# A change to a kernel

A Trainium2 kernel in raw Bass. Each change is traced through the code before it is run; then its result is given, and at the end why.

## The inputs

From the reference program:

~~~python
kernel_name = 'mk_cond_resid_d2_seqx_r8_5a005d'
~~~

The reference program's inputs, by name, type and shape:

~~~text
x: float32 [16, 128, 256]
cond_2048: float32 [16, 256]
L0_cond_W_ih: float32 [256, 768]
L0_cond_W_hh: float32 [256, 768]
L0_cond_b_ih: float32 [768]
L0_cond_b_hh: float32 [768]
L1_cond_ada_w: float32 [256, 1536]
L1_cond_ada_b: float32 [1536]
L1_cond_qkv_w: float32 [256, 6144]
L1_cond_qkv_b: float32 [6144]
L1_cond_out_w: float32 [2048, 256]
L1_cond_out_b: float32 [256]
L1_cond_ffn_w1: float32 [256, 1024]
L1_cond_ffn_b1: float32 [1024]
L1_cond_ffn_w2: float32 [1024, 256]
L1_cond_ffn_b2: float32 [256]
~~~

## The kernel

This version passes the check below. Parts that the changes do not touch are left out, as marked.

~~~python
import concourse.bass as bass
from concourse import mybir
from contextlib import ExitStack
import math
P = 128
B, T, D = 16, 128, 256
KD = D // P
GATES = 3 * D
GM = GATES // P
H, DH = 16, 128
INNER = H * DH
MLP = 4 * D
FM = MLP // P
ADA = 6 * D // P
QUAD = 4
NG = B // QUAD
N = QUAD * T
BS = 8
NBL = T // BS
GB = KD * B
assert BS * B == P
EPS = 1e-6
SCALE = DH ** -0.5
WCOLS = (3 * INNER * KD + H * D + KD * MLP + FM * D)
PB = 4
# ... lines 26 to 34 stand in the diff
B1 = BO + KD
B2 = B1 + FM
NB = B2 + KD
SH1, SC1, G1, SH2, SC2, G2 = (i * KD for i in range(6))
def build(nc, x, cols_in, gate_rows, W_ih, W_hh, ada_a, ada_r, ada_b, weights, out):
    f32, f16 = mybir.dt.float32, mybir.dt.float16
    ALU, ACT, AX = mybir.AluOpType, mybir.ActivationFunctionType, mybir.AxisListType
    ctx = ExitStack()
    with ctx:
        def sb(name, shape, dt=f32, scope=ctx):
            return scope.enter_context(nc.sbuf_tensor(name, shape, dt))
        def sem(name):
            return ctx.enter_context(nc.semaphore(name))
        ident = sb("ident", [P, P])
# ... lines 49 to 51 left out
        ada = sb("ada", [P, ADA, B])
        gbo = sb("gbo", [P, KD, B])
# ... lines 54 to 56 left out
        y_hi = sb("y_hi", [P, KD, B, T], f16)
        y_lo = sb("y_lo", [P, KD, B, T], f16)
# ... lines 59 to 96 left out
        xr2 = sb("xr2", [P, KD, B, T])
# ... lines 98 to 105 left out
        nat0 = sb("nat0", [P, QUAD, D])
        xn = sb("xn", [P, QUAD, D])
        yf = sb("yf", [P, QUAD, KD, T])
        qT_hi = sb("qT_hi", [P, N], f16)
        qT_lo = sb("qT_lo", [P, N], f16)
        kT_hi = sb("kT_hi", [P, N], f16)
        kT_lo = sb("kT_lo", [P, N], f16)
        v_hi = sb("v_hi", [P, 2, N], f16)
# ... lines 114 to 121 stand in the diff
        nmx = sb("nmx", [P, QUAD])
        den = sb("den", [P, QUAD])
        rden = sb("rden", [P, QUAD])
        gated = sb("gated", [P, KD, QUAD, T])
        hf = sb("hf", [P, 2, N])
        hid_hi = sb("hid_hi", [P, 2, N], f16)
        hid_lo = sb("hid_lo", [P, 2, N], f16)
        yT = sb("yT", [P, NG, QUAD, KD, T])
        bank = [ctx.enter_context(nc.psum_tensor(f"bank{i}", [P, 512], f32)) for i in range(8)]
        bT = small[:, 0:NB]
# ... lines 132 to 134 left out
        AT_O = KD * 3 * INNER
        AT_1 = AT_O + H * D
        AT_2 = AT_1 + KD * MLP
        wq_hi, wq_lo = (w[:, 0:AT_O].rearrange("p (k c) -> p k c", k=KD) for w in (w_hi, w_lo))
        wo_hi, wo_lo = (w[:, AT_O:AT_1] for w in (w_hi, w_lo))
        w1_hi, w1_lo = (w[:, AT_1:AT_2].rearrange("p (k c) -> p k c", k=KD) for w in (w_hi, w_lo))
        w2_hi, w2_lo = (w[:, AT_2:WCOLS].rearrange("p (m c) -> p m c", m=FM) for w in (w_hi, w_lo))
# ... lines 142 to 158 left out
        (ln_in, ln_ag, ln_p, ln_nat, ln_T, ln_st, ln_ve, ln_rstd, ln_xn, ln_B, ln_y, ln_hi, ln_lo) = sems(
            "ln_in ln_ag ln_p ln_nat ln_T ln_st ln_ve ln_rstd ln_xn ln_B ln_y ln_hi ln_lo")
# ... lines 161 to 164 left out
        (f_up, f_gelu, f_hi, f_lo, f_down, rest_a, rest_ok, f_out) = sems(
            "f_up f_gelu f_hi f_lo f_down rest_a rest_ok f_out")
        y_out = sem("y_out")
        block = ctx.enter_context(nc.Block())
        halves = (slice(0, GATES // 2), slice(GATES // 2, GATES))
        r_bank, z_bank, n_bank = (bank[0], bank[3]), (bank[1], bank[6]), (bank[2], bank[7])
        r_cols, z_cols = ([ps[:, 0:BS * GB].rearrange("p (t j) -> p t j", t=BS) for ps in pair]
                          for pair in (r_bank, z_bank))
        n_cols = [ps[:, :].rearrange("p (t j s) -> p t j s", t=BS, s=2) for ps in n_bank]
        row_ps, back_ps = bank[5][:, 0:D], bank[5][:, D:2 * D].rearrange("p (k c) -> p k c", k=KD)
# ... lines 175 to 182 stand in the diff
                sp.dma_start(x32[:, n % 4, :, :], x[n, :, :, :]).then_inc(x_in[n % 4], 16)
            def load_pieces(r):
                sp.dma_start(stage[:, r % 2, :], weights[:, r * PB * PC:(r + 1) * PB * PC]).then_inc(stage_in[r % 2], 16)
            sp.dma_start(grow[:, :], gate_rows).then_inc(grow_in, 16)
            sp.dma_start(small[:, :], cols_in).then_inc(small_in, 16)
# ... lines 188 to 190 left out
            sp.dma_start(adaw[:, :, :], ada_a).then_inc(adaw_in, 16)
            sp.dma_start(adab[:, :], ada_b[0:2 * D].unsqueeze(0).broadcast_to([P, 2 * D])).then_inc(adaw_in, 16)
            for r in range(NBL - 1):
                if r > 0:
                    sp.wait_ge(piece_lo, r * PB)
                load_pieces(r + 1)
                if r + 3 < NBL:
                    if r > 0:
                        sp.wait_ge(xr_ok, 2 * r)
# ... lines 200 to 208 stand in the diff
            sp.wait_ge(y_out, 16 * (NG - 1 + QUAD))
        @block.gpsimd
        def _(pool):
            nc.gpsimd.memset(ident[:, :], 0.0).then_inc(ident0, 1)
            pool.wait_ge(ident0, 1)
            nc.gpsimd.affine_select(out=ident[:, :], in_=ident[:, :], compare_op=ALU.not_equal, fill=1.0, base=0,
                                    pattern=[[-1, P]], channel_multiplier=1).then_inc(ident_ok, 1)
            pool.wait_ge(ident_ok, 1)
            nc.gpsimd.tensor_copy(ident16[:, :], ident[:, :]).then_inc(const_ok, 1)
            nc.gpsimd.memset(nhalf[:, :], -0.5).then_inc(const_ok, 1)
            add, sub, gtt = ALU.add, ALU.subtract, nc.gpsimd.tensor_tensor
# ... lines 220 to 249 left out
            rows_rstd(NBL - 1)
            pool.wait_ge(lb_lo, NBL)
            for j in (NBL * PB - 2, NBL * PB - 1):
# ... lines 253 to 272 stand in the diff
                        by_block(gb2[:, k, quad].unsqueeze(2).broadcast_to([P, QUAD, T])), add).then_inc(rest_a, 1)
                pool.wait_ge(rest_a, g * KD + KD)
# ... lines 275 to 287 stand in the diff
        @block.tensor
        def _(pe):
            def product(ps, w, a, start, stop):
                mm = nc.tensor.matmul
                mm(ps, w[0], a[0], start=start, stop=False, skip_group_check=True)
                mm(ps, w[1], a[0], start=False, stop=False, skip_group_check=True)
                return mm(ps, w[0], a[1], start=False, stop=stop, skip_group_check=True)
# ... lines 295 to 394 left out
            def first_head(which, t, start):
                w = slice(which * H * DH, which * H * DH + DH)
                ps = bank[which][:, :].rearrange("p (j t) -> p j t", j=QUAD)[:, :, t]
                for k in range(KD):
                    mm = product(ps, (wq_hi[:, k, w], wq_lo[:, k, w]), (y_hi[:, k, 0:QUAD, t], y_lo[:, k, 0:QUAD, t]),
                                 start and k == 0, k == KD - 1)
                return mm
            before, last = slice(0, T - BS), slice(T - BS, T)
# ... lines 403 to 408 left out
            def norm_rows(g):
                pe.wait_ge(ln_in, g + 1)
                pe.wait_ge(ln_y, g)
                for i in range(QUAD * KD):
                    j, k = i // KD, i % KD
                    at = (j % 2 * KD + k) * P
                    mm = nc.tensor.transpose(bank[6 + j // 2][:, at:at + P], tin[:, j, k, :], ident[:, :])
                mm.then_inc(ln_T, 1)
            def norm_back(g):
                pe.wait_ge(ln_xn, g + 1)
                for i in range(QUAD * KD):
                    j, k = i // KD, i % KD
# ... lines 421 to 563 stand in the diff
            for full, w, landed in ((wih32, W_ih, wih_in), (whh32, W_hh, whh_in)):
                for k in range(KD):
                    act.dma_start(full[:, k, :], w[:, k, :]).then_inc(landed[k], 16)
            def x_high(n):
                act.wait_ge(x_in[n % 4], (n // 4 + 1) * 16)
                nc.scalar.activation(xb_hi[:, n % 2, :, :], x32[:, n % 4, :, :], copy).then_inc(xt_hi, 1)
            def y_high(n):
                act.wait_ge(lb_B, n + 1)
                nc.scalar.activation(y_hi[:, :, :, n * BS:(n + 1) * BS],
                                     back_ps.rearrange("p k (b t) -> p k b t", b=B), copy).then_inc(lb_hi, 1)
# ... lines 574 to 590 left out
            for r in range(NBL):
                for s in range(BS):
# ... lines 593 to 603 left out
                        x_high(r + 2)
                    elif s in (2, 4, 6, 7):
                        piece_high(r * PB + (2, 4, 6, 7).index(s))
# ... lines 607 to 702 stand in the diff
            copy = nc.vector.tensor_copy
            nc.vector.memset(zz[:, :, :], 0.0)
            nc.vector.memset(zr[:, :, :], 0.0).then_inc(zero_ok, 1)
            nc.vector.memset(gpair[:, :], 0.0).then_inc(gpair0, 1)
            def spread(src, n):
                return src.unsqueeze(2).broadcast_to([P, n, B])
            dve.wait_ge(grow_in, 16)
            copy(ghi[:, :], grow[:, :]).then_inc(ghi_ok, 1)
# ... lines 711 to 776 left out
            for r in range(NBL):
                for s in range(BS):
# ... lines 779 to 810 left out
                    elif r == NBL - 1 and s == 5:
                        modulation_sums()
                    elif r == NBL - 1 and s == 7:
                        modulation_gates()
# ... lines 815 to 827 stand in the diff
                tt(part[:, 1, :], even_mean, odd_mean, ALU.subtract).then_inc(ln_ag, 1)
                tt(part[:, 2, :], even_m2, odd_m2, ALU.add).then_inc(ln_ag, 1)
                dve.wait_ge(ln_ag, g * 6 + 3)
                ts(mean[:, :], part[:, 0, :], 0.5, None, ALU.mult).then_inc(ln_ag, 1)
                stt(msq[:, :], part[:, 1, :], 0.25, part[:, 1, :], ALU.mult, ALU.mult).then_inc(ln_ag, 1)
                ts(mvar[:, :], part[:, 2, :], 1.0 / D, EPS, ALU.mult, ALU.add).then_inc(ln_ag, 1)
                dve.wait_ge(ln_ag, g * 6 + 6)
                tt(veps[:, :], msq[:, :], mvar[:, :], ALU.add).then_inc(ln_ve, 1)
            def norm_scale(g):
                dve.wait_ge(ln_rstd, g + 1)
                for j in range(QUAD):
# ... lines 839 to 945 stand in the diff
    from concourse.bass_utils import run_bass_kernel_spmd as _run
    a = {name: _np.asarray(v) for name, v in inputs.items()}
# ... lines 948 to 982 left out
~~~

## The check

Each version is built for the chip and then run in the instruction-level simulator with its race detector on. The run must end, and the outputs must be finite and agree with the reference within bounds. A version can fail by a data race, a semaphore race, a deadlock, NaN or inf, wrong values, a read of memory that it has not written, or a refusal by the build. The simulator fills memory that was never written with NaN and refuses most reads of bytes that still belong to an earlier tile. The race detector takes semaphore waits and drains, with what follows from them, as order. Queue order serves between TensorE's matmuls and transposes, except in the row-tile case below; on another engine it does not order a compute instruction's write after an earlier compute instruction's read, whatever the distance. It also counts as data races, when nothing orders them, two engines on one PSUM bank and 32-partition quadrant, reads included; two matmuls from different row tiles of one tiling mode into one bank and quadrant; and two Pool instructions in which different Q7 cores both read or both write the same 16 partitions, the cores being counted from each operand's start partition. A wait on an engine's compute instruction covers its earlier compute instructions. Most reads of SBUF or PSUM bytes last written under another tensor's name are refused, padding included.

## Change 1, to the kernel above

~~~diff
--- before.py
+++ after.py
@@ -26,9 +26,13 @@
 PC = WCOLS // (NBL * PB)
 assert PC * PB * NBL == WCOLS
 GK = 32 + 2 * GM
-NORM_END = 12
+HEADS = NG * H
 LAG = 3
-EARLY = 2
+TILES = NG * FM
+HALF = N // 2
+ROWS_AT, BACK_AT = 13, 17
+FORWARD, BACK = {5: 0, 6: 1}, {9: 0, 10: 1}
+HIGH = {13: 0, 14: 1}
 BI, BH, BA, BQ = 0, GM, 2 * GM, 2 * GM + ADA
 BV = BQ + 2 * H
 BO = BQ + 3 * H
@@ -114,8 +118,8 @@
         v_lo = sb("v_lo", [P, 2, N], f16)
         pT_hi = sb("pT_hi", [P, N], f16)
         pT_lo = sb("pT_lo", [P, N], f16)
-        aT_hi = sb("aT_hi", [P, N], f16)
-        aT_lo = sb("aT_lo", [P, N], f16)
+        aT_hi = sb("aT_hi", [P, 2, N], f16)
+        aT_lo = sb("aT_lo", [P, 2, N], f16)
         prob = sb("prob", [P, QUAD, T])
         pn = sb("pn", [P, 2, QUAD, T])
         mx = sb("mx", [P, QUAD])
@@ -175,8 +179,6 @@
         xr_v = xr[:, :, :, :].rearrange("p k n (b t) -> p k b n t", b=B)
         def by_block(ap):
             return ap.rearrange("p j (n t) -> p j n t", t=BS)
-        def cols(at, n):
-            return slice(at, at + n) if isinstance(at, int) else bass.ds(at, n)
         @block.sync
         def _(sp):
             def load_x(n):
@@ -200,9 +202,9 @@
                     load_x(r + 3)
                 if r == 2:
                     sp.dma_start(adar[:, :, :], ada_r).then_inc(rest_in, 16)
-            with sp.Fori(0, NG - 1) as g:
+            for g in range(NG - 1):
                 sp.wait_ge(f_out, g * QUAD + QUAD)
-                sp.dma_start(out[:, cols(g, 1), :, :, :], yT[:, cols(g, 1), :, :, :]).then_inc(y_out, 16)
+                sp.dma_start(out[:, g, :, :, :], yT[:, g, :, :, :]).then_inc(y_out, 16)
             for j in range(QUAD):
                 sp.wait_ge(f_out, (NG - 1) * QUAD + j + 1)
                 sp.dma_start(out[:, NG - 1, j, :, :], yT[:, NG - 1, j, :, :]).then_inc(y_out, 16)
@@ -253,20 +255,20 @@
                 piece_low(j, T)
             def norm_in(g):
                 pool.wait_ge(o_res, g + 1)
-                if not (isinstance(g, int) and g == 0):
+                if g > 0:
                     pool.wait_ge(ln_T, g)
                 nc.gpsimd.tensor_copy(tin[:, :, :, :].rearrange("p j k t -> p k j t"),
-                                      xr2[:, :, cols(g * QUAD, QUAD), :]).then_inc(ln_in, 1)
+                                      xr2[:, :, g * QUAD:(g + 1) * QUAD, :]).then_inc(ln_in, 1)
             def norm_rstd(g):
                 pool.wait_ge(ln_ve, g + 1)
                 gtt(rstd[:, :], veps[:, :], nhalf[:, 0:QUAD], ALU.pow).then_inc(ln_rstd, 1)
             def norm_low(g):
-                pool.wait_ge(ln_hi, g + 1)
-                quad = cols(g * QUAD, QUAD)
+                pool.wait_ge(ln_hi, 2 * g + 2)
+                quad = slice(g * QUAD, (g + 1) * QUAD)
                 gtt(y_lo[:, :, quad, :].rearrange("p k j t -> p j k t"), yf[:, :, :, :],
                     y_hi[:, :, quad, :].rearrange("p k j t -> p j k t"), sub).then_inc(ln_lo, 1)
             def sum_rest(g):
-                quad = cols(g * QUAD, QUAD)
+                quad = slice(g * QUAD, (g + 1) * QUAD)
                 pool.wait_ge(o_res, g + 1)
                 for k in range(KD):
                     gtt(xr_v[:, k, quad, :, :], xr_v[:, k, quad, :, :],
@@ -275,13 +277,12 @@
                 for k in range(KD):
                     op = gtt(xr_v[:, k, quad, :, :], xr_v[:, k, quad, :, :], by_block(xr2[:, k, quad, :]), add)
                 op.then_inc(rest_ok, 1)
-            norm_in(0)
-            with pool.Fori(0, NG - 1) as g:
+            for g in range(NG - 1):
+                norm_in(g)
                 sum_rest(g)
-            with pool.Fori(0, NG - 1) as g:
                 norm_rstd(g)
-                norm_in(g + 1)
                 norm_low(g)
+            norm_in(NG - 1)
             norm_rstd(NG - 1)
             norm_low(NG - 1)
             sum_rest(NG - 1)
@@ -421,143 +422,157 @@
                     at = (j % 2 * KD + k) * P
                     mm = nc.tensor.transpose(bank[6 + j // 2][:, at:at + P], xn[:, j, k * P:(k + 1) * P], ident[:, :])
                 mm.then_inc(ln_B, 1)
-            def norm_pair(back, pair):
+            def norm_pair(g, back, pair):
                 if back:
-                    pe.wait_ge(ln_xn, 1)
+                    pe.wait_ge(ln_xn, g + 1)
                 else:
-                    pe.wait_ge(ln_in, 1)
+                    pe.wait_ge(ln_in, g + 1)
                 for i in range(2 * KD):
                     j, k = 2 * pair + i // KD, i % KD
                     src = xn[:, j, k * P:(k + 1) * P] if back else tin[:, j, k, :]
                     mm = nc.tensor.transpose(bank[4][:, i * P:(i + 1) * P], src, ident[:, :])
                 mm.then_inc(ln_B if back and pair else ln_T if pair else ln_p, 1)
-            def project_out(g, head, first, last):
-                pe.wait_ge(a_l, g * H + (head + 1))
+            def project_out(d):
+                g, head = d // H, d % H
+                pe.wait_ge(a_l, d + 1)
+                if g > 0 and head == 0:
+                    pe.wait_ge(o_gated, g)
                 for k in range(KD):
-                    w = cols(head * D + k * P, P)
-                    mm = product(bank[6 + k][:, :], (wo_hi[:, w], wo_lo[:, w]), (aT_hi[:, :], aT_lo[:, :]),
-                                 first, last)
-                if last:
+                    w = slice(head * D + k * P, head * D + (k + 1) * P)
+                    mm = product(bank[6 + k][:, :], (wo_hi[:, w], wo_lo[:, w]), (aT_hi[:, d % 2, :], aT_lo[:, d % 2, :]),
+                                 head == 0, head == H - 1)
+                if head == H - 1:
                     mm.then_inc(o_mm, 1)
-            def up(g, m):
-                first = isinstance(g, int) and g == 0
-                quad = cols(g * QUAD, QUAD)
+            def turn(d):
+                pe.wait_ge(s_pn, d + 1)
+                for j in range(QUAD):
+                    mm = nc.tensor.transpose(bank[4][:, j * T:(j + 1) * T], pn[:, d % 2, j, :], ident[:, :])
+                mm.then_inc(p_T, 1)
+            def tall(d, which, free, ready):
+                g, head = d // H, d % H
+                if d == 0:
+                    mm = first_head(which, last, False)
+                else:
+                    pe.wait_ge(free, d)
+                    w = slice((which * H + head) * DH, (which * H + head + 1) * DH)
+                    for k in range(KD):
+                        mm = product(bank[which][:, :], (wq_hi[:, k, w], wq_lo[:, k, w]),
+                                     (y_hi[:, k, g * QUAD:(g + 1) * QUAD, :], y_lo[:, k, g * QUAD:(g + 1) * QUAD, :]),
+                                     k == 0, k == KD - 1)
+                mm.then_inc(ready, 1)
+            def queries(d):
+                tall(d, 0, q_l, q_mm)
+            def keys(d):
+                tall(d, 1, k_l, k_mm)
+            def values(d):
+                g, head = d // H, d % H
+                if d > 0:
+                    pe.wait_ge(v_l, d)
+                w = slice((2 * H + head) * DH, (2 * H + head + 1) * DH)
+                for j in range(QUAD):
+                    for k in range(KD):
+                        mm = product(bank[2][:, j * DH:(j + 1) * DH],
+                                     (y_hi[:, k, g * QUAD + j, :], y_lo[:, k, g * QUAD + j, :]),
+                                     (wq_hi[:, k, w], wq_lo[:, k, w]), j == 0 and k == 0, k == KD - 1)
+                mm.then_inc(v_mm, 1)
+            def scores(d):
+                pe.wait_ge(q_l, d + 1)
+                pe.wait_ge(k_l, d + 1)
+                if d > 0:
+                    pe.wait_ge(s_exp, d)
+                for j in range(QUAD):
+                    c = slice(j * T, (j + 1) * T)
+                    mm = product(bank[3][:, c], (qT_hi[:, c], qT_lo[:, c]), (kT_hi[:, c], kT_lo[:, c]),
+                                 j == 0, True)
+                mm.then_inc(s_mm, 1)
+            def attend(d):
+                pe.wait_ge(p_l, d + 1)
+                for j in range(QUAD):
+                    c = slice(j * T, (j + 1) * T)
+                    mm = product(bank[5][:, c], (v_hi[:, d % 2, c], v_lo[:, d % 2, c]), (pT_hi[:, c], pT_lo[:, c]),
+                                 j == 0, True)
+                mm.then_inc(a_mm, 1)
+            def up(t):
+                g, m = t // FM, t % FM
+                quad = slice(g * QUAD, (g + 1) * QUAD)
                 if m == 0:
                     pe.wait_ge(ln_lo, g + 1)
-                if not (first and m < 2):
-                    pe.wait_ge(f_gelu, g * FM + (m - 1))
+                if t > 1:
+                    pe.wait_ge(f_gelu, t - 1)
                 w = slice(m * P, (m + 1) * P)
                 for k in range(KD):
                     mm = product(bank[m % 2][:, :], (w1_hi[:, k, w], w1_lo[:, k, w]),
                                  (y_hi[:, k, quad, :], y_lo[:, k, quad, :]), k == 0, k == KD - 1)
                 mm.then_inc(f_up, 1)
-            def down(g, m):
-                pe.wait_ge(f_lo, g * FM + (m + 1))
-                if m == 0 and not (isinstance(g, int) and g == 0):
-                    pe.wait_ge(f_out, g * QUAD)
+            def down(t):
+                g, m = t // FM, t % FM
+                pe.wait_ge(f_lo, t + 1)
+                if m == 0 and g > 1:
+                    pe.wait_ge(f_out, (g - 1) * QUAD)
                 for k in range(KD):
-                    w, a = slice(k * P, (k + 1) * P), m % 2
-                    mm = product(bank[2 + k][:, :], (w2_hi[:, m, w], w2_lo[:, m, w]),
-                                 (hid_hi[:, a, :], hid_lo[:, a, :]), m == 0, m == FM - 1)
+                    w = slice(k * P, (k + 1) * P)
+                    mm = product(bank[2 + g % 2 * 2 + k][:, :], (w2_hi[:, m, w], w2_lo[:, m, w]),
+                                 (hid_hi[:, m % 2, :], hid_lo[:, m % 2, :]), m == 0, m == FM - 1)
                 mm.then_inc(f_down, 1)
-            def step(g, i, u, new=True, old=True, add=None, between=None, after=None):
-                done = g * H + i
-                some = not (isinstance(done, int) and done == 0)
-                quad = cols(g * QUAD, QUAD)
-                y = [(y_hi[:, k, quad, :], y_lo[:, k, quad, :]) for k in range(KD)]
-                if old:
-                    pe.wait_ge(s_pn, done - 1)
-                    for j in range(QUAD):
-                        mm = nc.tensor.transpose(bank[4][:, j * T:(j + 1) * T], pn[:, u, j, :], ident[:, :])
-                    mm.then_inc(p_T, 1)
-                if new:
-                    if some:
-                        pe.wait_ge(q_l, done)
-                    for k in range(KD if some else 0):
-                        w = cols(i * DH, DH)
-                        mm = product(bank[0][:, :], (wq_hi[:, k, w], wq_lo[:, k, w]), y[k], k == 0, k == KD - 1)
-                    (mm if some else first_head(0, last, False)).then_inc(q_mm, 1)
-                if add:
-                    project_out(*add)
-                if between:
-                    between[0](*between[1:])
-                if new:
-                    if some:
-                        pe.wait_ge(k_l, done)
-                    for k in range(KD if some else 0):
-                        w = cols((i + H) * DH, DH)
-                        mm = product(bank[1][:, :], (wq_hi[:, k, w], wq_lo[:, k, w]), y[k], k == 0, k == KD - 1)
-                    (mm if some else first_head(1, last, False)).then_inc(k_mm, 1)
-                if old:
-                    pe.wait_ge(p_l, done - 1)
-                    for j in range(QUAD):
-                        c = slice(j * T, (j + 1) * T)
-                        mm = product(bank[5][:, c], (v_hi[:, u, c], v_lo[:, u, c]), (pT_hi[:, c], pT_lo[:, c]),
-                                     j == 0, True)
-                    mm.then_inc(a_mm, 1)
-                if after:
-                    after[0](*after[1:])
-                if new:
-                    if some:
-                        pe.wait_ge(v_l, done)
-                    w = cols((i + 2 * H) * DH, DH)
-                    for j in range(QUAD):
-                        for k in range(KD):
-                            mm = product(bank[2][:, j * DH:(j + 1) * DH],
-                                         (y_hi[:, k, g * QUAD + j, :], y_lo[:, k, g * QUAD + j, :]),
-                                         (wq_hi[:, k, w], wq_lo[:, k, w]), j == 0 and k == 0, k == KD - 1)
-                    mm.then_inc(v_mm, 1)
-                    pe.wait_ge(q_l, done + 1)
-                    pe.wait_ge(k_l, done + 1)
-                    if some:
-                        pe.wait_ge(s_exp, done)
-                    for j in range(QUAD):
-                        c = slice(j * T, (j + 1) * T)
-                        mm = product(bank[3][:, c], (qT_hi[:, c], qT_lo[:, c]), (kT_hi[:, c], kT_lo[:, c]),
-                                     j == 0, True)
-                    mm.then_inc(s_mm, 1)
-            def middle(g):
-                last = isinstance(g, int)
-                for i in range(LAG, NORM_END if last else LAG + 1):
-                    if last and i > LAG:
-                        pe.wait_ge(ln_nat, sum(LAG + n < i for n in pair_steps))
-                    step(g, i, i % 2, add=(g, i - LAG, i == LAG, False),
-                         after=(norm_pair,) + pair_steps[i - LAG] if last and i - LAG in pair_steps else None)
-                with pe.Fori(NORM_END if last else LAG + 1, H - 1, 2) as i:
-                    for u in (0, 1):
-                        step(g, i + u, u, add=(g, i + (u - LAG), False, False))
-            pair_steps = {0: (False, 0), 1: (False, 1), 4: (True, 0), 5: (True, 1)}
-            for i in range(LAG):
-                if i == 1:
+            def last_down():
+                g, m = NG - 1, FM - 1
+                for j in range(QUAD):
+                    if j % 2 == 0:
+                        pe.wait_ge(f_lo, TILES + j // 2)
+                    c = slice(j * T, (j + 1) * T)
+                    for k in range(KD):
+                        w = slice(k * P, (k + 1) * P)
+                        mm = product(bank[2 + g % 2 * 2 + k][:, c], (w2_hi[:, m, w], w2_lo[:, m, w]),
+                                     (hid_hi[:, m % 2, c], hid_lo[:, m % 2, c]), False, True)
+                    mm.then_inc(f_down, 1)
+            for d in range(HEADS):
+                g, i = d // H, d % H
+                if d == 1:
                     pe.wait_ge(piece_lo, NBL * PB)
-                step(0, i, i % 2, old=i >= 2)
-            with pe.Fori(0, NG - 1) as g:
-                middle(g)
-                for i in range(LAG):
-                    step(g + 1, i, i % 2, add=(g, H - LAG + i, False, i == LAG - 1))
-                pe.wait_ge(o_gated, g + 1)
-            middle(NG - 1)
-            add = [(NG - 1, H - LAG + i, False, i == LAG - 1) for i in range(LAG)]
-            step(NG - 1, H, 0, new=False, add=add[0], between=(up, 0, 0))
-            step(NG - 1, H + 1, 1, new=False, add=add[1], between=(up, 0, 1), after=(down, 0, 0))
-            step(NG - 1, H + 2, 0, new=False, old=False, add=add[2])
-            def tiles_to_end(g, normalise):
-                for m in range(EARLY, FM):
-                    up(g, m)
-                    down(g, m - 1)
-                    if normalise and m == EARLY:
-                        pe.wait_ge(o_gated, NG)
-                        norm_rows(g + 1)
-                    if normalise and m == EARLY + 2:
-                        norm_back(g + 1)
-            with pe.Fori(0, NG - 1) as g:
-                tiles_to_end(g, True)
-                up(g + 1, 0)
-                down(g, FM - 1)
-                up(g + 1, 1)
-                down(g + 1, 0)
-            tiles_to_end(NG - 1, False)
-            down(NG - 1, FM - 1)
+                if g > 0 and i - 1 in FORWARD:
+                    pe.wait_ge(ln_nat, 4 * (g - 1) + FORWARD[i - 1] + 1)
+                if g > 0 and i - 1 in BACK:
+                    pe.wait_ge(ln_nat, 4 * (g - 1) + BACK[i - 1] + 3)
+                if d > 1:
+                    turn(d - 2)
+                if d == 0 or d > 2:
+                    queries(d)
+                if d >= LAG and not (g > 0 and i == LAG):
+                    project_out(d - LAG)
+                keys(d)
+                if d > 1:
+                    attend(d - 2)
+                if g > 0 and i in FORWARD:
+                    norm_pair(g - 1, False, FORWARD[i])
+                if g > 0 and i in BACK:
+                    norm_pair(g - 1, True, BACK[i])
+                values(d)
+                if d < 2:
+                    queries(d + 1)
+                scores(d)
+                if g > 0 and i == LAG:
+                    project_out(d - LAG)
+            turn(HEADS - 2)
+            up(0)
+            project_out(HEADS - 3)
+            attend(HEADS - 2)
+            turn(HEADS - 1)
+            up(1)
+            project_out(HEADS - 2)
+            attend(HEADS - 1)
+            down(0)
+            up(2)
+            project_out(HEADS - 1)
+            down(1)
+            for t in range(3, TILES):
+                up(t)
+                down(t - 1)
+                if t == ROWS_AT:
+                    pe.wait_ge(o_gated, NG)
+                    norm_rows(NG - 1)
+                elif t == BACK_AT:
+                    norm_back(NG - 1)
+            last_down()
         @block.scalar
         def _(act):
             copy, ident_f = ACT.Copy, ACT.Identity
@@ -607,96 +622,103 @@
                     elif s == 5 and r > 0:
                         y_high(r - 1)
             y_high(NBL - 1)
-            def norm_high(g):
+            def norm_high(g, half):
                 act.wait_ge(ln_y, g + 1)
-                nc.scalar.activation(y_hi[:, :, cols(g * QUAD, QUAD), :].rearrange("p k j t -> p j k t"),
-                                     yf[:, :, :, :], copy).then_inc(ln_hi, 1)
-            def gate_out(g):
+                two = slice(2 * half, 2 * half + 2)
+                b = slice(g * QUAD + 2 * half, g * QUAD + 2 * half + 2)
+                nc.scalar.activation(y_hi[:, :, b, :].rearrange("p k j t -> p j k t"), yf[:, two, :, :], copy
+                                     ).then_inc(ln_hi, 1)
+            def gate_out(g, k, seqs=range(QUAD)):
                 act.wait_ge(o_mm, g + 1)
-                for k in range(KD):
-                    for j in range(QUAD):
-                        b = g * QUAD + j
-                        op = nc.scalar.activation(gated[:, k, j, :], bank[6 + k][:, j * T:(j + 1) * T], ident_f,
-                                                  bias=gbo[:, k, cols(b, 1)], scale=ada[:, G1 + k, cols(b, 1)])
-                op.then_inc(o_gated, 1)
-            def norm_copy(pair):
-                act.wait_ge(*pair_ready[pair])
-                nc.scalar.activation(nat0[:, 2 * (pair % 2):2 * (pair % 2) + 2, :],
-                                     bank[4][:, :].rearrange("p (j d) -> p j d", j=2), copy).then_inc(ln_nat, 1)
-            pair_ready = [(ln_p, 1), (ln_T, 1), (ln_p, 2), (ln_B, 1)]
-            def feed_forward(g, m):
-                first = isinstance(g, int) and g == 0
-                act.wait_ge(f_up, g * FM + (m + 1))
-                if not (first and m < 2):
-                    act.wait_ge(f_lo, g * FM + (m - 1))
-                nc.scalar.activation(hf[:, m % 2, :], bank[m % 2][:, :], ACT.Gelu,
-                                     bias=bT[:, B1 + m:B1 + m + 1]).then_inc(f_gelu, 1)
-                act.wait_ge(f_gelu, g * FM + (m + 1))
-                if not (first and m < 2):
-                    act.wait_ge(f_down, g * FM + (m - 1))
-                nc.scalar.activation(hid_hi[:, m % 2, :], hf[:, m % 2, :], copy).then_inc(f_hi, 1)
-            def step(g, i, u, new=True, soft=True, old=None, gated_group=None, between=None, after=None):
-                done = g * H + i
-                if old is not None:
-                    act.wait_ge(p_T, done - 1)
-                    nc.scalar.activation(pT_hi[:, :], bank[4][:, :], copy).then_inc(p_h, 1)
-                if soft:
-                    act.wait_ge(s_nm, done)
-                    if not (isinstance(done, int) and done == 1):
-                        act.wait_ge(s_pn, done - 1)
-                    for j in range(QUAD):
-                        op = nc.scalar.activation(prob[:, j, :], bank[3][:, j * T:(j + 1) * T], ACT.Exp,
-                                                  bias=nmx[:, j:j + 1], scale=SCALE, accum_out=den[:, j:j + 1])
-                    op.then_inc(s_exp, 1)
-                if new:
-                    act.wait_ge(q_mm, done + 1)
-                    if soft:
-                        act.wait_ge(s_mm, done)
-                    nc.scalar.activation(qT_hi[:, :], bank[0][:, :], ident_f,
-                                         bias=bT[:, cols(i + BQ, 1)]).then_inc(q_h, 1)
-                    act.wait_ge(k_mm, done + 1)
-                    nc.scalar.activation(kT_hi[:, :], bank[1][:, :], ident_f,
-                                         bias=bT[:, cols(i + BQ + H, 1)]).then_inc(k_h, 1)
-                if gated_group is not None:
-                    gate_out(gated_group)
-                if between:
-                    between[0](*between[1:])
-                if old is not None:
-                    act.wait_ge(a_mm, done - 1)
-                    nc.scalar.activation(aT_hi[:, :], bank[5][:, :], ident_f,
-                                         bias=bT[:, cols(old, 1)]).then_inc(a_h, 1)
-                if after:
-                    after[0](*after[1:])
-                if new:
-                    act.wait_ge(v_mm, done + 1)
-                    nc.scalar.activation(v_hi[:, u, :], bank[2][:, :], copy).then_inc(v_h, 1)
-            def middle(g):
-                last = isinstance(g, int)
-                for i in range(LAG, NORM_END if last else LAG + 1):
-                    step(g, i, i % 2, old=BV + i - 2, after=other[i - LAG] if last and i - LAG in other else None)
-                with act.Fori(NORM_END if last else LAG + 1, H - 1, 2) as i:
-                    for u in (0, 1):
-                        step(g, i + u, u, old=i + (BV + u - 2))
-            other = {0: (norm_copy, 0), 1: (norm_copy, 1), 4: (norm_copy, 2), 5: (norm_copy, 3), 8: (norm_high, 0)}
-            for i in range(LAG):
-                step(0, i, i % 2, soft=i >= 1, old=BV + i - 2 if i >= 2 else None)
-            with act.Fori(0, NG - 1) as g:
-                middle(g)
-                for i in range(LAG):
-                    step(g + 1, i, i % 2, old=BV + (i - 2) % H, gated_group=g if i == LAG - 1 else None)
-            middle(NG - 1)
-            step(NG - 1, H, 0, new=False, old=BV + H - 2, between=(feed_forward, 0, 0))
-            step(NG - 1, H + 1, 1, new=False, soft=False, old=BV + H - 1, between=(feed_forward, 0, 1))
-            gate_out(NG - 1)
-            with act.Fori(0, NG - 1) as g:
-                for m in range(EARLY, FM):
-                    feed_forward(g, m)
-                    if m == EARLY + 3:
-                        norm_high(g + 1)
-                for m in range(EARLY):
-                    feed_forward(g + 1, m)
-            for m in range(EARLY, FM):
-                feed_forward(NG - 1, m)
+                for j in seqs:
+                    b = g * QUAD + j
+                    op = nc.scalar.activation(gated[:, k, j, :], bank[6 + k][:, j * T:(j + 1) * T], ident_f,
+                                              bias=gbo[:, k, b:b + 1], scale=ada[:, G1 + k, b:b + 1])
+                if k == KD - 1 and seqs[-1] == QUAD - 1:
+                    op.then_inc(o_gated, 1)
+            def norm_copy(g, back, pair):
+                if pair == 0:
+                    act.wait_ge(ln_p, 2 * g + back + 1)
+                elif back:
+                    act.wait_ge(ln_B, g + 1)
+                else:
+                    act.wait_ge(ln_T, g + 1)
+                nc.scalar.activation(nat0[:, 2 * pair:2 * pair + 2, :], bank[4][:, :].rearrange("p (j d) -> p j d", j=2),
+                                     copy).then_inc(ln_nat, 1)
+            def prob_high(d):
+                act.wait_ge(p_T, d + 1)
+                nc.scalar.activation(pT_hi[:, :], bank[4][:, :], copy).then_inc(p_h, 1)
+            def softmax(d):
+                act.wait_ge(s_nm, d + 1)
+                if d > 0:
+                    act.wait_ge(s_pn, d)
+                for j in range(QUAD):
+                    op = nc.scalar.activation(prob[:, j, :], bank[3][:, j * T:(j + 1) * T], ACT.Exp,
+                                              bias=nmx[:, j:j + 1], scale=SCALE, accum_out=den[:, j:j + 1])
+                op.then_inc(s_exp, 1)
+            def query_high(d):
+                act.wait_ge(q_mm, d + 1)
+                if d > 0:
+                    act.wait_ge(s_mm, d)
+                nc.scalar.activation(qT_hi[:, :], bank[0][:, :], ident_f,
+                                     bias=bT[:, BQ + d % H:BQ + d % H + 1]).then_inc(q_h, 1)
+            def key_high(d):
+                act.wait_ge(k_mm, d + 1)
+                nc.scalar.activation(kT_hi[:, :], bank[1][:, :], ident_f,
+                                     bias=bT[:, BQ + H + d % H:BQ + H + d % H + 1]).then_inc(k_h, 1)
+            def value_high(d):
+                act.wait_ge(v_mm, d + 1)
+                nc.scalar.activation(v_hi[:, d % 2, :], bank[2][:, :], copy).then_inc(v_h, 1)
+            def attend_high(d):
+                act.wait_ge(a_mm, d + 1)
+                nc.scalar.activation(aT_hi[:, d % 2, :], bank[5][:, :], ident_f,
+                                     bias=bT[:, BV + d % H:BV + d % H + 1]).then_inc(a_h, 1)
+            def feed_forward(t, parts=(slice(0, N),)):
+                a = t % 2
+                act.wait_ge(f_up, t + 1)
+                if t > 1:
+                    act.wait_ge(f_lo, t - 1)
+                    act.wait_ge(f_down, t - 1)
+                for i, c in enumerate(parts):
+                    nc.scalar.activation(hf[:, a, c], bank[a][:, c], ACT.Gelu,
+                                         bias=bT[:, B1 + t % FM:B1 + t % FM + 1]).then_inc(f_gelu, 1)
+                    act.wait_ge(f_gelu, t + i + 1)
+                    nc.scalar.activation(hid_hi[:, a, c], hf[:, a, c], copy).then_inc(f_hi, 1)
+            for d in range(HEADS):
+                g, i = d // H, d % H
+                if d > 1:
+                    prob_high(d - 2)
+                if d > 0:
+                    softmax(d - 1)
+                query_high(d)
+                key_high(d)
+                if g > 0 and i == LAG - 1:
+                    gate_out(g - 1, 0)
+                if d > 1:
+                    attend_high(d - 2)
+                if g > 0 and i in FORWARD:
+                    norm_copy(g - 1, False, FORWARD[i])
+                if g > 0 and i in BACK:
+                    norm_copy(g - 1, True, BACK[i])
+                if g > 0 and i in HIGH:
+                    norm_high(g - 1, HIGH[i])
+                value_high(d)
+                if g > 0 and i == LAG - 1:
+                    gate_out(g - 1, 1)
+            prob_high(HEADS - 2)
+            softmax(HEADS - 1)
+            feed_forward(0)
+            attend_high(HEADS - 2)
+            prob_high(HEADS - 1)
+            feed_forward(1)
+            attend_high(HEADS - 1)
+            for t in range(2, TILES - 1):
+                feed_forward(t)
+                if 4 <= t < 8:
+                    gate_out(NG - 1, (t - 4) // 2, range(2 * (t % 2), 2 * (t % 2) + 2))
+                elif t in (BACK_AT + 3, BACK_AT + 4):
+                    norm_high(NG - 1, t - BACK_AT - 3)
+            feed_forward(TILES - 1, (slice(0, HALF), slice(HALF, N)))
         @block.vector
         def _(dve):
             tt, ts, stt = nc.vector.tensor_tensor, nc.vector.tensor_scalar, nc.vector.scalar_tensor_tensor
@@ -815,13 +837,15 @@
             for work in row_work.values():
                 work(NBL - 1)
             def rows(g, j):
-                return nat0[:, j, :] if isinstance(g, int) else bank[6 + j // 2][:, j % 2 * D:(j % 2 + 1) * D]
+                return nat0[:, j, :] if g < NG - 1 else bank[6 + j // 2][:, j % 2 * D:(j % 2 + 1) * D]
             def norm_stats(g):
-                if isinstance(g, int):
-                    dve.wait_ge(ln_nat, 2)
-                dve.wait_ge(ln_T, g + 1)
+                if g < NG - 1:
+                    dve.wait_ge(ln_nat, 4 * g + 2)
+                else:
+                    dve.wait_ge(ln_T, g + 1)
                 for j in range(QUAD):
                     nc.vector.bn_stats(st6[:, j, :], rows(g, j)).then_inc(ln_st, 1)
+            def norm_var(g):
                 dve.wait_ge(ln_st, g * QUAD + QUAD)
                 even_mean, even_m2, odd_mean, odd_m2 = (st6[:, :, i] for i in (1, 2, 4, 5))
                 tt(part[:, 0, :], even_mean, odd_mean, ALU.add).then_inc(ln_ag, 1)
@@ -839,107 +863,119 @@
                     op = ts(xn[:, j, :], rows(g, j), mean[:, j:j + 1], rstd[:, j:j + 1],
                             ALU.subtract, ALU.mult)
                 op.then_inc(ln_xn, 1)
-            def norm_modulate(g, seqs=range(QUAD)):
-                if isinstance(g, int):
-                    dve.wait_ge(ln_nat, 4)
+            def norm_modulate(g, seqs):
+                if g < NG - 1:
+                    dve.wait_ge(ln_nat, 4 * g + 4)
                 else:
+                    dve.wait_ge(ln_B, g + 1)
+                if g > 0:
                     dve.wait_ge(ln_lo, g)
-                dve.wait_ge(ln_B, g + 1)
                 for j in seqs:
                     for k in range(KD):
-                        b = cols(g * QUAD + j, 1)
-                        op = ts(yf[:, j, k, :], rows(g, j)[:, k * P:(k + 1) * P], ada[:, SC2 + k, b],
-                                ada[:, SH2 + k, b], ALU.mult, ALU.add)
+                        b = g * QUAD + j
+                        op = ts(yf[:, j, k, :], rows(g, j)[:, k * P:(k + 1) * P], ada[:, SC2 + k, b:b + 1],
+                                ada[:, SH2 + k, b:b + 1], ALU.mult, ALU.add)
                 if seqs[-1] == QUAD - 1:
                     op.then_inc(ln_y, 1)
-            def feed_forward(g, m):
-                dve.wait_ge(f_hi, g * FM + (m + 1))
-                tt(hid_lo[:, m % 2, :], hf[:, m % 2, :], hid_hi[:, m % 2, :], ALU.subtract).then_inc(f_lo, 1)
-            def step(g, i, u, new=True, soft=True, old=None, between=None, after=None):
-                done = g * H + i
-                if soft:
-                    dve.wait_ge(s_mm, done)
-                    nc.vector.reduce_max(mx[:, :], bank[3][:, :].rearrange("p (j s) -> p j s", j=QUAD),
-                                         AX.X).then_inc(s_mx, 1)
-                    dve.wait_ge(s_mx, done)
-                    nc.vector.tensor_scalar_mul(nmx[:, :], mx[:, :], -SCALE).then_inc(s_nm, 1)
-                    dve.wait_ge(v_h, done)
-                    tt(v_lo[:, 1 - u, :], bank[2][:, :], v_hi[:, 1 - u, :], ALU.subtract).then_inc(v_l, 1)
-                if old is not None:
-                    dve.wait_ge(p_h, done - 1)
-                    tt(pT_lo[:, :], bank[4][:, :], pT_hi[:, :], ALU.subtract).then_inc(p_l, 1)
-                if soft:
-                    dve.wait_ge(s_exp, done)
-                    nc.vector.reciprocal(rden[:, :], den[:, :]).then_inc(s_rd, 1)
-                    dve.wait_ge(s_rd, done)
-                    tt(pn[:, 1 - u, :, :], prob[:, :, :], rden[:, :].unsqueeze(2).broadcast_to([P, QUAD, T]),
-                       ALU.mult).then_inc(s_pn, 1)
-                if new:
-                    dve.wait_ge(q_h, done + 1)
-                    stt(qT_lo[:, :], bank[0][:, :], bT[:, cols(i + BQ, 1)], qT_hi[:, :], ALU.add,
-                        ALU.subtract).then_inc(q_l, 1)
-                    dve.wait_ge(k_h, done + 1)
-                    stt(kT_lo[:, :], bank[1][:, :], bT[:, cols(i + BQ + H, 1)], kT_hi[:, :], ALU.add,
-                        ALU.subtract).then_inc(k_l, 1)
-                if between:
-                    between[0](*between[1:])
-                if old is not None:
-                    dve.wait_ge(a_h, done - 1)
-                    stt(aT_lo[:, :], bank[5][:, :], bT[:, cols(old, 1)], aT_hi[:, :], ALU.add,
-                        ALU.subtract).then_inc(a_l, 1)
-                if after:
-                    after[0](*after[1:])
-            def middle(g):
-                last = isinstance(g, int)
-                for i in range(LAG, NORM_END if last else LAG + 1):
-                    step(g, i, i % 2, old=BV + i - 2, after=other[i - LAG] if last and i - LAG in other else None)
-                with dve.Fori(NORM_END if last else LAG + 1, H - 1, 2) as i:
-                    for u in (0, 1):
-                        step(g, i + u, u, old=i + (BV + u - 2))
+            def score_max(d):
+                dve.wait_ge(s_mm, d + 1)
+                nc.vector.reduce_max(mx[:, :], bank[3][:, :].rearrange("p (j s) -> p j s", j=QUAD),
+                                     AX.X).then_inc(s_mx, 1)
+                dve.wait_ge(s_mx, d + 1)
+                nc.vector.tensor_scalar_mul(nmx[:, :], mx[:, :], -SCALE).then_inc(s_nm, 1)
+            def value_low(d):
+                dve.wait_ge(v_h, d + 1)
+                tt(v_lo[:, d % 2, :], bank[2][:, :], v_hi[:, d % 2, :], ALU.subtract).then_inc(v_l, 1)
+            def prob_low(d):
+                dve.wait_ge(p_h, d + 1)
+                tt(pT_lo[:, :], bank[4][:, :], pT_hi[:, :], ALU.subtract).then_inc(p_l, 1)
+            def softmax(d):
+                dve.wait_ge(s_exp, d + 1)
+                nc.vector.reciprocal(rden[:, :], den[:, :]).then_inc(s_rd, 1)
+                dve.wait_ge(s_rd, d + 1)
+                tt(pn[:, d % 2, :, :], prob[:, :, :], rden[:, :].unsqueeze(2).broadcast_to([P, QUAD, T]),
+                   ALU.mult).then_inc(s_pn, 1)
+            def query_low(d):
+                dve.wait_ge(q_h, d + 1)
+                stt(qT_lo[:, :], bank[0][:, :], bT[:, BQ + d % H:BQ + d % H + 1], qT_hi[:, :], ALU.add,
+                    ALU.subtract).then_inc(q_l, 1)
+            def key_low(d):
+                dve.wait_ge(k_h, d + 1)
+                stt(kT_lo[:, :], bank[1][:, :], bT[:, BQ + H + d % H:BQ + H + d % H + 1], kT_hi[:, :], ALU.add,
+                    ALU.subtract).then_inc(k_l, 1)
+            def attend_low(d):
+                dve.wait_ge(a_h, d + 1)
+                stt(aT_lo[:, d % 2, :], bank[5][:, :], bT[:, BV + d % H:BV + d % H + 1], aT_hi[:, d % 2, :], ALU.add,
+                    ALU.subtract).then_inc(a_l, 1)
             def residual(g):
-                quad = cols(g * QUAD, QUAD)
+                quad = slice(g * QUAD, (g + 1) * QUAD)
                 dve.wait_ge(o_gated, g + 1)
                 for k in range(KD):
                     op = tt(by_block(xr2[:, k, quad, :]), by_block(gated[:, k, :, :]), xr_v[:, k, quad, :, :], ALU.add)
                 op.then_inc(o_res, 1)
-            other = {2: (norm_stats, 0), 3: (norm_scale, 0), 6: (norm_modulate, 0, (0, 1)),
-                     7: (norm_modulate, 0, (2, 3))}
-            for i in range(LAG):
-                step(0, i, i % 2, soft=i >= 1, old=BV + i - 2 if i >= 2 else None)
-            with dve.Fori(0, NG - 1) as g:
-                middle(g)
-                for i in range(LAG):
-                    step(g + 1, i, i % 2, old=BV + (i - 2) % H)
-                residual(g)
-            middle(NG - 1)
-            step(NG - 1, H, 0, new=False, old=BV + H - 2, between=(feed_forward, 0, 0))
-            step(NG - 1, H + 1, 1, new=False, soft=False, old=BV + H - 1, between=(feed_forward, 0, 1))
-            residual(NG - 1)
-            def sum_group(g):
-                dve.wait_ge(f_down, g * FM + FM)
+            def feed_forward(t, parts=(slice(0, N),)):
+                for i, c in enumerate(parts):
+                    dve.wait_ge(f_hi, t + i + 1)
+                    tt(hid_lo[:, t % 2, c], hf[:, t % 2, c], hid_hi[:, t % 2, c], ALU.subtract).then_inc(f_lo, 1)
+            def sum_group(g, seqs):
+                dve.wait_ge(f_down, (g + 1) * FM)
                 dve.wait_ge(rest_ok, g + 1)
-                for j in range(QUAD):
-                    b = cols(g * QUAD + j, 1)
+                for j in seqs:
+                    if g == NG - 1:
+                        dve.wait_ge(f_down, (g + 1) * FM + j)
+                    b = g * QUAD + j
                     for k in range(KD):
-                        op = stt(yT[:, cols(g, 1), j, k, :].rearrange("p g (n t) -> p g n t", t=BS),
-                                 by_block(bank[2 + k][:, j * T:(j + 1) * T].unsqueeze(1)), ada[:, G2 + k, b],
-                                 xr_v[:, k, b, :, :], ALU.mult, ALU.add)
+                        op = stt(yT[:, g, j, k, :].rearrange("p (n t) -> p n t", t=BS),
+                                 bank[2 + g % 2 * 2 + k][:, j * T:(j + 1) * T].rearrange("p (n t) -> p n t", t=BS),
+                                 ada[:, G2 + k, b:b + 1], xr_v[:, k, b, :, :], ALU.mult, ALU.add)
                     op.then_inc(f_out, 1)
-            with dve.Fori(0, NG - 1) as g:
-                for m in range(EARLY, FM):
-                    feed_forward(g, m)
-                    if m == EARLY:
-                        norm_stats(g + 1)
-                    elif m == EARLY + 1:
-                        norm_scale(g + 1)
-                    elif m == EARLY + 2:
-                        norm_modulate(g + 1)
-                sum_group(g)
-                for m in range(EARLY):
-                    feed_forward(g + 1, m)
-            for m in range(EARLY, FM):
-                feed_forward(NG - 1, m)
-            sum_group(NG - 1)
+            for d in range(HEADS):
+                g, i = d // H, d % H
+                if d > 0:
+                    score_max(d - 1)
+                    value_low(d - 1)
+                if d > 1:
+                    prob_low(d - 2)
+                if d > 0:
+                    softmax(d - 1)
+                query_low(d)
+                key_low(d)
+                if d > 1:
+                    attend_low(d - 2)
+                if g > 0 and i == LAG:
+                    residual(g - 1)
+                elif g > 0 and i == 7:
+                    norm_stats(g - 1)
+                    norm_var(g - 1)
+                elif g > 0 and i == 8:
+                    norm_scale(g - 1)
+                elif g > 0 and i in (11, 12):
+                    norm_modulate(g - 1, range(2 * (i - 11), 2 * (i - 11) + 2))
+            score_max(HEADS - 1)
+            value_low(HEADS - 1)
+            prob_low(HEADS - 2)
+            softmax(HEADS - 1)
+            feed_forward(0)
+            attend_low(HEADS - 2)
+            prob_low(HEADS - 1)
+            feed_forward(1)
+            attend_low(HEADS - 1)
+            for t in range(2, TILES - 1):
+                feed_forward(t)
+                if t >= FM and t % FM < 2:
+                    sum_group(t // FM - 1, range(2 * (t % FM), 2 * (t % FM) + 2))
+                elif t == FM + 2:
+                    residual(NG - 1)
+                elif t == ROWS_AT:
+                    norm_stats(NG - 1)
+                elif t == ROWS_AT + 1:
+                    norm_var(NG - 1)
+                elif t == ROWS_AT + 2:
+                    norm_scale(NG - 1)
+                if t in (BACK_AT + 1, BACK_AT + 2):
+                    norm_modulate(NG - 1, range(2 * (t - BACK_AT - 1), 2 * (t - BACK_AT - 1) + 2))
+            feed_forward(TILES - 1, (slice(0, HALF), slice(HALF, N)))
+            sum_group(NG - 1, range(QUAD))
 def kernel(**inputs):
     import numpy as _np
     import concourse.bacc as _bacc
~~~

### Trace

1. The hunks, in order. Sizes: NG=4, H=16, KD=2, QUAD=4, N=512, FM=8, so HEADS=64 and TILES=32.
- Constants: HEADS, TILES, HALF=256, ROWS_AT=13, BACK_AT=17 and the FORWARD, BACK and HIGH step tables replace NORM_END and EARLY.
- `aT_hi`, `aT_lo` gain a slot dimension of 2 (1 KiB more per partition each).
- `cols` is removed. The SP output DMAs become a Python loop on `f_out` and `y_out`.
- Pool: the order becomes norm_in, sum_rest, norm_rstd, norm_low per group for groups 0 to 2; `ln_hi` now counts two per group.
- PE: `step` becomes turn, queries, keys, values, scores, attend and project_out by head number d (banks 0 to 7). norm_pair serves groups 0 to 2 in bank 4. down alternates banks 2,3 with 4,5. The new `last_down` goes sequence by sequence.
- ACT: gate_out is split by k, norm_copy runs per group, norm_high runs in halves, and the last feed_forward runs in halves.
- DVE: the same unrolling; norm_var is split off; sum_group is split by sequences, with per-sequence `f_down` waits for the last group.

2. Start of heads. Does `queries(1)`, now issued at d=0, read weights before `pe.wait_ge(piece_lo, NBL * PB)` at d=1? PC is 20480/64 = 320. Its columns end at 6144+256=6400, so the highest piece is 19. `values(0)`, issued before it in both versions, reads up to column 10368, piece 32. The wait that covers piece 32 is in lines left out. Queries of head 1 need only lower pieces and follow on the same engine, so the move adds no new need if pieces complete in order.
For progress, `queries(1)` waits q_l>=1, which comes from query_low(0) with no later PE work. `queries(2)` at d=1 waits q_l>=2, which needs softmax(0), hence scores(0), already issued. Heads 0 to 2 advance.

3. Bank 4 in a middle trip, d=21 (g=1, i=5). turn(19), then attend(19) waits p_l>=20, so both readers of bank 4 are done. norm_pair(0, False, 0) then writes bank 4 and increments `ln_p` to 1. ACT norm_copy waits 2*0+0+1=1. At d=22 PE waits ln_nat>=1 before turn(20). Backward pairs at i=9,10 use ln_p>=2, ln_B>=1 and ln_nat>=3,4. The four copies per group match `4 * g + 2` and `4 * g + 4` on DVE.

4. Bank 5 and the deferred project_out. At d=19 (g=1, i=3), project_out(16) moves after scores, so its a_l>=17 wait no longer precedes attend(17). Can attend(17) overwrite bank 5 while attend_low(16) reads it? attend(17) waits p_l>=18. prob_low(17) is issued on DVE at d=19, after attend_low(16) at d=18, and that wait covers earlier DVE instructions. attend_low waited on a_h, so the ACT read is covered too.
The aT slots: attend_high(17) writes slot 1, last read by project_out(15). It waits a_mm>=18, from an attend that PE issues after that project_out. This closes.

5. Banks 6 and 7. For g=1, project_out(15) at d=18 raises o_mm to 1. ACT gates k=0 after key_high(18) and k=1 after value_high(18), raising o_gated to 1. PE waits for that at head 0 in project_out(16), after scores(19). No cycle appears.
Final group: t=4,5 gate k=0 and t=6,7 gate k=1, so o_gated reaches 4. DVE residual(3) is at t=10, giving o_res=4, then ln_in=4. PE norm_rows is at t=13, norm_scale at t=15, norm_back at t=17, modulation at t=18,19, norm_high at t=20,21 (ln_hi=8), and ln_lo=4 is wanted by up(24). All precede their consumers.

6. norm_high and yf. norm_low(g) waits ln_hi>=2g+2, both halves. norm_modulate(g) waits ln_lo>=g before rewriting yf. y_hi of group g-1 was last read by PE before d=16g, while ACT rewrites it at i=13,14 after many later PE increments. This closes.

7. Feed-forward entry. down(0) writes banks 2,3 after f_lo>=1. DVE issues feed_forward(0) after value_low(63) and softmax(63), so the readers of bank 2 and of bank 3 are covered. down(8) writes banks 4,5; project_out(63) waited a_l>=64 and attend(63) waited p_l>=64. down(16) waits f_out>=4 and down(24) waits f_out>=8. During t=8,9 DVE reads banks 2,3 while PE writes 4,5 and 0,1, which are different banks.

8. The last tile. f_down is 31 after down(30). `last_down` does, for j=0..3, both k:
`mm = product(bank[2 + g % 2 * 2 + k][:, c], ...)`, then `mm.then_inc(f_down, 1)`.
With g=3 the banks are 4 and 5. Values: j=0 gives 32, j=1 gives 33, j=2 gives 34, j=3 gives 35. The f_lo waits are TILES=32 and 33; two half tiles bring f_lo from 31 to 33, so the counts meet.

9. The consumer: sum_group(3) waits f_down>=32, then for j=0 `dve.wait_ge(f_down, (g + 1) * FM + j)` =32, and reads `bank[2 + g % 2 * 2 + k][:, j * T:(j + 1) * T]`, that is bank 4 and bank 5, columns 0:128. Is anything holding PE back from those banks meanwhile? PE's j=1 has `if j % 2 == 0` false, so it has no wait at all, and it writes columns 128:256 of banks 4 and 5 on all 128 partitions. PE's j=2 waits only f_lo>=33, which DVE raised before sum_group began. Nothing in last_down waits on `f_out`. DVE's read for j=0 is therefore unordered with PE's writes for j=1, 2 and 3.

10. Do disjoint columns save it? The Trainium skill's PSUM page says a TensorE write and a VectorE read of the same bank and quadrant collide even at disjoint columns, and that guarding must be by bank × quadrant. The check counts this as a data race. The earlier groups do not have it, because sum_group there reads banks that down has left for the other pair. The removed code waited for the whole of the last down before summing.

11. Other places. ACT's halves of hf read bank 1 while PE writes only banks 4,5. hid_hi in halves: PE j=0,1 read columns 0:256 while ACT and DVE write 256:512, disjoint SBUF bytes. out DMAs wait f_out 13 to 16 per sequence, matching the four increments of group 3. Operand shapes in sum_group agree at [128,16,8].

12. Weighing: the waits in heads and feed-forward add up and no cycle was found. The one fault is in the tail: PE's last_down for j=1..3 and DVE's sum_group(3) for earlier j touch banks 4 and 5 with no order between them. It follows from missing waits, so it holds on every schedule for a detector that works by order. The forecast is a data race, by PSUM bank conflict.

Verdict before the run: it fails with a data race (chance of passing: 5 in 100).

### Result

The version failed with a data race.

~~~text
PsumBankConflict: PSUM bank conflict (core 0): DVE READ(bank4) and the earlier PE WRITE(bank4) both use PSUM bank 4, partitions 0-31, and nothing orders them: the earlier instruction is PE instruction #10259 and engine DVE is only synchronized with PE instructions through #10256.
Prior Instruction I-11688 :  PE Matmult out=[dt.float32@bank4_set+128:[[512, 128], [1, 128]]] in=[dt.float16@hid_lo_set+640:[[1024, 128], [1, 128]], dt.float16@w_hi_set+20224:[[20480, 128], [1, 128]]] start_tensor_calc=False stop_tensor_calc=True tile_size=(128, 128) tile_position=(0, 0) 
Current Instruction I-17290 : DVE TensorScalarPtr wait:S[f_down]>=32 out=[dt.float32@yT_set+3072:[[4096, 128], [1, 128]]] in=[dt.float32@bank4_set:[[512, 128], [1, 128]], dt.float32@ada_set+172:[[192, 128], [1, 1]], dt.float32@xr_set+96:[[4096, 128], [128, 16], [1, 8]]] op0=AluOpType.mult reverse0=False op1=AluOpType.add reverse1=False apply_transpose=False is_tensor_scalar_addr=False is_scalar_tensor_tensor=True is_tensor_tensor_scan=False negate_second_output=False 
~~~

## Trying a fix

Steps 8 to 10 found this fault. DVE's read of `bank4` at `f_down` >= 32 is covered only through PE #10256, while PE #10259 writes columns from 128, the j=1 slice. A repair must hold every read of `sum_group(3)` until `last_down` has ended, at `f_down` 35.

~~~diff
--- before.py
+++ after.py
@@ -923,5 +923,5 @@
                 for j in seqs:
                     if g == NG - 1:
-                        dve.wait_ge(f_down, (g + 1) * FM + j)
+                        dve.wait_ge(f_down, (g + 1) * FM + QUAD - 1)
                     b = g * QUAD + j
                     for k in range(KD):
~~~

`last_down` raises `f_down` from 31 to 35, and 32 + QUAD - 1 is 35, so the wait can be met and covers all PE writes to banks 4 and 5. PE waits there only for `f_lo` 32 and 33, which DVE raises earlier, so no cycle arises. The half tiles and the output per sequence stay. The remaining risk is a wrong value, or a fault in left-out lines, that the conflict hid. Chance of passing: 93 in 100.

The patched version passed the check.

The run confirms that holding the reads until `f_down` 35 cures the fault in the check; the patched version was not run on a chip. It gives up summing early sequences while PE finishes later ones, but keeps the half tiles. "A repair must hold every read" is too strong: PE could keep the second half of the last group in banks 6 and 7 for all of its FM tiles, since `last_down` only adds to sums begun at `down(24)`. Those banks are free by then, and each half's sum would wait for the last write to its own pair.

## Why change 1 failed

A count reached by one piece orders only that piece and PE's earlier work; the PSUM page of the Trainium skill and the stated check both guard by bank and quadrant. Before the change, one count covered the whole last `down`, and the next group's `down` waited for `f_out` before reusing banks 2 and 3.

A chip is at risk too: if the accesses overlap, that page gives `PSUM_COLLISION`, status 1004, and mostly wrong data for colliding reads (not run).

The trace in hindsight. The forecast was right. Step 9 decided it: "has no wait at all" for j=1, against a DVE read released at `f_down` 32; step 10 closed the escape through disjoint columns. The counts in step 8 (32 to 35, `f_lo` 32 and 33) recount correctly. Step 2 rests partly on left-out lines: the wait covering piece 32 is not printed, and its close is conditional on pieces completing in order. The failing run reported nothing before the final sum, and the patched version, which keeps the schedule of the heads and feed-forward, settles those doubts for the simulator. The trace named no second fault.

To carry over. When a last matmul is split so that VectorE or ScalarE can start on the finished part, check that every later piece goes to another PSUM bank, or another quadrant, or waits for the reader, or that the reader waits for it, as in the patch. A per-piece completion count orders only the pieces already counted.
